# A change to a kernel

A Trainium2 kernel in raw Bass. Each change is traced through the code before it is run; then its result is given, and at the end why.

## The inputs

From the reference program:

~~~python
kernel_name = 'mk_recurrent_d2_jaxref_r8_2af2d1'
~~~

The reference program's inputs, by name, type and shape:

~~~text
L0_attn_x: float32 [8, 512, 128]
L0_attn_Wq: float32 [128, 128]
L0_attn_bq: float32 [128]
L0_attn_Wk: float32 [128, 128]
L0_attn_bk: float32 [128]
L0_attn_Wv: float32 [128, 128]
L0_attn_bv: float32 [128]
L0_attn_Wp: float32 [128, 128]
L0_attn_bp: float32 [128]
L0_ffn_gate_w: float32 [128, 8]
L0_ffn_w_gate: float32 [8, 128, 256]
L0_ffn_w_up: float32 [8, 128, 256]
L0_ffn_w_down: float32 [8, 256, 128]
L0_ffn_ws_gate: float32 [128, 256]
L0_ffn_ws_up: float32 [128, 256]
L0_ffn_ws_down: float32 [256, 128]
L1_attn_Wq: float32 [256, 128]
L1_attn_Wk: float32 [256, 128]
L1_attn_Wv: float32 [128, 128]
L1_attn_Wo: float32 [128, 128]
L1_ffn_cn_w1: float32 [128, 128]
L1_ffn_cn_b1: float32 [128]
L1_ffn_cn_w2: float32 [128, 64]
L1_ffn_cn_b2: float32 [64]
L1_ffn_cn_w3: float32 [64, 32]
L1_ffn_cn_b3: float32 [32]
L1_ffn_cn_w4: float32 [32, 1]
L1_ffn_cn_b4: float32 [1]
L1_ffn_gc_w1: float32 [128, 64]
L1_ffn_gc_b1: float32 [64]
L1_ffn_gc_w2: float32 [64, 32]
L1_ffn_gc_b2: float32 [32]
L1_ffn_gc_w3: float32 [32, 1]
L1_ffn_gc_b3: float32 [1]
L1_ffn_adaptive_range: float32 [1]
~~~

## The kernel

This version passes the check below. Parts that the changes do not touch are left out, as marked.

~~~python
from contextlib import ExitStack
import numpy as np
import concourse.bass as bass
from concourse import mybir
F32 = mybir.dt.float32
BF16 = mybir.dt.bfloat16
F32R = mybir.dt.float32r
U32 = mybir.dt.uint32
ALU = mybir.AluOpType
ACT = mybir.ActivationFunctionType
AX_X = mybir.AxisListType.X
P = 128
C = 128
B, T = 8, 512
TT = T // P
NT = B * TT
H, DH = 16, 8
DQ1 = 16
GH = 4
NG = H // GH
STRIP = P // GH
NCOMP = C + H
STEPS = NG * TT
PAIRS = ((0, 0), (0, 1), (1, 0), (1, 1), (0, 2), (2, 0))
KROWS = 96
# ... lines 26 to 28 left out
EXPERTS, DFF = 8, 256
CHUNKS = DFF // P
EPS_L1 = 1e-12
def wait(engine, semaphore, count):
    if isinstance(count, int) and count <= 0:
        return
    engine.wait_ge(semaphore, count)
def shape_constants():
    ident = np.eye(P, dtype=np.float32)
# ... lines 38 to 62 left out
CONST_COLS = 3 * P + NG * NCOMP + P + EXPERTS * EXPERTS
def build_program(nc, io):
    with ExitStack() as whole:
        def keep(name, shape, dt=F32):
            return whole.enter_context(nc.sbuf_tensor(name, shape, dt))
        S = {}
        S["bank"] = [whole.enter_context(nc.psum_tensor(f"bank{i}", [P, T], F32)) for i in range(2)]
        S["quad"] = whole.enter_context(nc.psum_tensor("quad", [P, 4, T], F32))
        S["av"] = whole.enter_context(nc.psum_tensor("av", [P, T], F32))
        S["misc"] = whole.enter_context(nc.psum_tensor("misc", [P, T], F32))
# ... lines 73 to 80 left out
        S["wT"] = keep("wT", [C, 4 * C])
        S["bqk"] = keep("bqk", [C, 2])
        S["bv"] = keep("bv", [C, 1])
        S["bp"] = keep("bp", [P, C])
        S["w1T"] = keep("w1T", [C, 6 * C])
        for name, a, b in (("wq1T", 0, 2), ("wk1T", 2, 4), ("wv1T", 4, 5), ("wo1T", 5, 6)):
            S[name] = S["w1T"][:, a * C:b * C]
        S["gate"] = keep("gate", [C, EXPERTS])
        S["route"] = keep("route", [P, NT, EXPERTS])
        S["qs"] = [keep(f"q_stack{i}", [P, H, T], BF16) for i in range(2)]
# ... lines 91 to 198 stand in the diff
        def sb(name, shape, dt=F32):
            return ctx.enter_context(nc.sbuf_tensor(f"{tag}_{name}", shape, dt))
        def sem(name):
            return ctx.enter_context(nc.semaphore(f"{tag}_{name}"))
        xc = sb("normalised", [P, NT, C])
        stats = sb("stats", [P, NT, 6])
        mean_var = sb("mean_var", [P, NT, 2])
        vare = sb("vare", [P, NT])
        std = sb("std", [P, NT])
        rstd = sb("rstd", [P, NT])
        measured = sem("measured")
        joined = sem("joined")
        shifted = sem("shifted")
        rooted = sem("rooted")
        inverted = sem("inverted")
        scaled = sem("scaled")
        turned = sem("turned")
        stored = sem("stored")
        block = ctx.enter_context(nc.Block())
# ... lines 218 to 220 left out
        def _(dve):
            for c in range(B + 1):
                if c < B:
                    if loaded is not None:
                        dve.wait_ge(loaded[c], 16)
                    for t in range(TT * c, TT * (c + 1)):
                        last = dve.bn_stats(out=stats[:, t, :], in_=x[:, t, :])
                    last.then_inc(measured, 1)
                if c >= 1:
                    dve.wait_ge(rooted, c)
                    dve.reciprocal(rstd[:, tiles(c - 1)], std[:, tiles(c - 1)]).then_inc(inverted, 1)
                if c < B:
                    dve.wait_ge(measured, c + 1)
                    for t in range(TT * c, TT * (c + 1)):
                        last = dve.bn_aggr(out=mean_var[:, t, :], in_=stats[:, t, :])
                    last.then_inc(joined, 1)
                    dve.wait_ge(joined, c + 1)
                    dve.tensor_scalar(vare[:, tiles(c)], mean_var[:, tiles(c), 1], EPS_LN, None, ALU.add).then_inc(shifted, 1)
                if c >= 1:
                    dve.wait_ge(inverted, c)
                    for t in range(TT * (c - 1), TT * c):
                        last = dve.tensor_scalar(xc[:, t, :], x[:, t, :], mean_var[:, t, 0:1], rstd[:, t:t + 1],
                                                 ALU.subtract, ALU.mult)
                    last.then_inc(scaled, 1)
        @block.scalar
        def _(act):
            def store(c):
                act.wait_ge(turned, c + 1)
                act.activation(xnT[:, T * c:T * (c + 1)], S["bank"][c % 2][:, :], ACT.Copy).then_inc(stored, 1)
            for c in range(B):
                act.wait_ge(shifted, c + 1)
                act.activation(std[:, tiles(c)], vare[:, tiles(c)], ACT.Sqrt).then_inc(rooted, 1)
                if c >= 2:
                    store(c - 2)
            store(B - 2)
            store(B - 1)
        @block.tensor
        def _(pe):
            for c in range(B):
                pe.wait_ge(scaled, c + 1)
                if c >= 2:
                    pe.wait_ge(stored, c - 1)
                for t in range(TT):
                    last = pe.transpose(S["bank"][c % 2][:, t * P:(t + 1) * P], xc[:, TT * c + t, :], S["ident"])
                last.then_inc(turned, 1)
def attention0(nc, io, S):
    scale = DH ** -0.5
    with ExitStack() as ctx:
        def sb(name, shape, dt=F32):
            return ctx.enter_context(nc.sbuf_tensor("a0_" + name, shape, dt))
        def sem(name):
            return ctx.enter_context(nc.semaphore("a0_" + name))
        full = [sb(f"full{i}", [P, T]) for i in range(2)]
        parts = [sb(f"parts{i}", [P, 2, T], F32R) for i in range(2)]
        qs, ks = ([S[name][i // 2][:, 8 * (i % 2):8 * (i % 2) + 8, :].rearrange("p h t -> p (h t)").bitcast(F32)
                   .rearrange("p (c t) -> p c t", c=NG) for i in range(4)] for name in ("qs", "ks"))
        va = [sb(f"va{i}", [P, TT, H, STRIP]) for i in range(2)]
        probs = sb("probs", [P, 8, T])
        osb = [sb(f"osb{i}", [P, 2, T]) for i in range(2)]
        nmax = [sb(f"nmax{i}", [P, P]) for i in range(2)]
        nparts = sb("nparts", [DQ1, 2, P], F32R)
        rden = sb("rden", [P, 2, 2, H])
        yn = sb("yn", [P, TT, C])
# ... lines 284 to 291 stand in the diff
                        .rearrange("p (t e j) -> p t e j", e=E, j=E) for i in range(2))
        stats = sb("stats", [P, NT, 6])
        mean_var = sb("mean_var", [P, NT, 2])
        vare, std, rstd = sb("vare", [P, NT]), sb("std", [P, NT]), sb("rstd", [P, NT])
        measured, joined, varied, rooted = sem("measured"), sem("joined"), sem("varied"), sem("rooted")
        inverted, scaled, ln_turned, ln_stored = sem("inverted"), sem("scaled"), sem("ln_turned"), sem("ln_stored")
        written = sem("written")
        high, split_q, split_k = sem("high"), sem("split_q"), sem("split_k")
# ... lines 300 to 302 left out
        col_mm, col_free = sem("col_mm"), sem("col_free")
        n_high = sem("n_high")
        av_mm, o_read = sem("av_mm"), sem("o_read")
        gate_mm, bias_mm, bias_done = sem("gate_mm"), sem("bias_mm"), sem("bias_done")
# ... lines 307 to 310 left out
        av = S["av"]
        wT = S["wT"]
        score_banks = (S["bank"][0], S["bank"][1], S["misc"])
        block = ctx.enter_context(nc.Block())
# ... lines 315 to 324 left out
        for s in range(-AHEAD, LAST):
# ... lines 326 to 331 left out
            if s >= 16 and s % 16 == 6:
                units.append(("proj", s // 16 - 1, 0))
            if (s + AHEAD) % TT == 0 and TT <= s + AHEAD <= LAST:
                units.append(("turn", (s + AHEAD) // TT - 1, 0))
        units += [("gather", B - 1, 0), ("gather", B - 1, 1), ("proj", B - 1, 0)]
        row_no = {u: n for n, u in enumerate(units)}
        cols = [("qk", 0, 0), ("qk", 0, 1), ("v", 0, 0), ("qk", 1, 0), ("qk", 1, 1)]
        for s in range(LAST):
            b, t = s // 16, s % 16
# ... lines 341 to 348 stand in the diff
        col_no = {u: n for n, u in enumerate(cols)}
        def row_slot(n):
            return S["quad"][:, 2 * (n % 2):2 * (n % 2) + 2, :]
        def col_bank(n):
            return score_banks[n % 3]
        def tiles(c):
            return slice(TT * c, TT * (c + 1))
        @block.sync
        def _(sp):
            def spread(b, op):
                wait(sp, (split_q, split_k)[op], b + 1)
# ... lines 360 to 368 stand in the diff
                    src = S["spread"][b % 2][op].rearrange("r n (d c) t -> (r n d) (c t)", d=DH)
                    sp.dma_start(dst[b % 4].rearrange("p c t -> p (c t)"), src).then_inc(stacked[b % 2], 16)
            def max_rows(quad):
                b, c = quad // NG, quad % NG
                wait(sp, row_free, row_no["turn", quad, 0] + 1)
                for i in range(2):
                    for j in range(GH):
# ... lines 376 to 392 stand in the diff
            def split_one(b, op, done):
                f, pt = full[op], parts[op]
                wait(pool, col_free, col_no["qk", b, op] + 1)
# ... lines 396 to 403 stand in the diff
                pool.wait_ge(zeroed, i + 1)
                pool.memset(va[i][:, :, 0::2, DH:DH + 1], 1.0)
# ... lines 406 to 411 stand in the diff
        @block.tensor
        def _(pe):
            def q_k(b, op):
                n = col_no["qk", b, op]
                wait(pe, col_free, n - 2)
                pe.matmul(col_bank(n)[:, :], wT[:, op * C:(op + 1) * C], S["xnT"][:, T * b:T * (b + 1)], start=True, stop=True)\
                  .then_inc(col_mm, 1)
            def values(b):
                n = col_no["v", b, 0]
                wait(pe, col_free, n - 2)
                for t in range(TT):
# ... lines 423 to 430 stand in the diff
            def output_bias():
                pe.matmul(S["quad"][:, 2, 0:C], S["bv"][:, 0:1].broadcast_to([C, P]), wT[:, 3 * C:4 * C],
                          start=True, stop=True).then_inc(bias_mm, 1)
            def maxima(m, i):
                n = row_no["max", m, i]
                quad, qt = m // TT, m % TT
                b, c = quad // NG, quad % NG
# ... lines 438 to 446 left out
            def turn(quad):
                n = row_no["turn", quad, 0]
                wait(pe, row_free, max(n - 1, row_no["max", TT * quad + TT - 1, 1] + 1))
                pe.transpose(row_slot(n)[:, 0, 0:P], nmax[quad % 2][:, :], S["ident"]).then_inc(row_mm, 1)
            def score(s, j):
# ... lines 452 to 456 left out
                wait(pe, col_free, n - 2)
# ... lines 458 to 460 left out
            def weigh(s, part):
                b, c, kt = s // 16, s % 16 // TT, s % TT
                if part == 0:
                    wait(pe, col_free, col_no["s", s, GH - 1] + 1)
# ... lines 465 to 485 left out
            def turn_y(b):
                n = col_no["y", b, 0]
                wait(pe, col_free, n - 2)
# ... lines 489 to 492 left out
            def project(b):
                n = row_no["proj", b, 0]
                wait(pe, row_free, n - 1)
                wait(pe, col_free, col_no["y", b, 0] + 1)
                for t in range(TT):
                    last = pe.matmul(row_slot(n)[:, 0, t * P:(t + 1) * P], yT[:, t * P:(t + 1) * P], wT[:, 3 * C:4 * C],
                                     start=True, stop=True)
                last.then_inc(row_mm, 1)
            def turn_x(c):
                pe.wait_ge(scaled, c + 1)
                wait(pe, ln_stored, c - 1)
# ... lines 504 to 523 stand in the diff
                if s + AHEAD == TT:
                    turn(0)
            pe.wait_ge(route_step, 1)
            for s in range(LAST):
# ... lines 528 to 536 left out
                if s + AHEAD < LAST:
                    maxima(s + AHEAD, 1)
                if t in (1, 2) and b >= 1:
# ... lines 540 to 547 stand in the diff
                    values(b + 1)
                if s >= 1:
                    weigh(s - 1, 1)
# ... lines 551 to 558 left out
        @block.scalar
        def _(act):
            def read_qk(b, op):
                n = col_no["qk", b, op]
# ... lines 563 to 568 stand in the diff
                wait(act, col_mm, n + 1)
                if b >= 2:
                    wait(act, av_mm, 16 * (b - 1))
                got = col_bank(n).rearrange("p (t h d) -> p t h d", t=TT, d=DH)
                act.activation(va[b % 2][:, :, 0::2, 0:DH], got[:, :, 0::2, :], ACT.Copy)
                act.activation(va[b % 2][:, :, 1::2, DH + 1:2 * DH + 1], got[:, :, 1::2, :], ACT.Copy).then_inc(col_free, 1)
            def exps(s):
                for j in range(GH):
                    n = col_no["s", s, j]
# ... lines 578 to 580 left out
                    act.activation(probs[:, (GH * s + j) % 8, :], col_bank(n)[:, :], ACT.Exp, scale=scale).then_inc(col_free, 1)
            def read_o(b, half):
# ... lines 583 to 585 left out
                act.activation(osb[b % 2][:, half, :], av[:, :], ACT.Copy).then_inc(o_read, 1)
            def read_y(b):
                n = col_no["y", b, 0]
# ... lines 589 to 591 left out
                act.activation(yT[:, :], col_bank(n)[:, :], ACT.Copy).then_inc(col_free, 1)
            def root(c):
                act.wait_ge(varied, c + 1)
                act.activation(std[:, tiles(c)], vare[:, tiles(c)], ACT.Sqrt).then_inc(rooted, 1)
# ... lines 596 to 602 stand in the diff
            read_qk(0, 1)
            root(2)
            store(1)
# ... lines 606 to 610 left out
                store(c - 2)
            store(B - 2)
            store(B - 1)
# ... lines 614 to 619 stand in the diff
                b, t = s // 16, s % 16
                exps(s)
                if t == 0 and b >= 1:
                    read_o(b - 1, 1)
                if t == 8:
# ... lines 625 to 632 stand in the diff
            read_y(B - 1)
        @block.vector
        def _(dve):
            def normalise(c):
                if c < B:
                    dve.wait_ge(S["x_loaded"][c], 16)
                    for t in range(TT * c, TT * (c + 1)):
                        last = dve.bn_stats(out=stats[:, t, :], in_=x[:, t, :])
                    last.then_inc(measured, 1)
                if c >= 1:
                    dve.wait_ge(rooted, c)
                    dve.reciprocal(rstd[:, tiles(c - 1)], std[:, tiles(c - 1)]).then_inc(inverted, 1)
                if c < B:
                    dve.wait_ge(measured, c + 1)
                    for t in range(TT * c, TT * (c + 1)):
                        last = dve.bn_aggr(out=mean_var[:, t, :], in_=stats[:, t, :])
                    last.then_inc(joined, 1)
                    dve.wait_ge(joined, c + 1)
                    dve.tensor_scalar(vare[:, tiles(c)], mean_var[:, tiles(c), 1], EPS_LN, None, ALU.add).then_inc(varied, 1)
                if c >= 1:
                    dve.wait_ge(inverted, c)
                    for t in range(TT * (c - 1), TT * c):
# ... lines 655 to 667 stand in the diff
                quad, qt = m // TT, m % TT
                at = 2 * TT * (1 - i) + qt
                wait(dve, row_mm, n + 1)
                dve.tensor_reduce(nmax[quad % 2][:, at:at + 2 * TT:TT], row_slot(n)[:, :, :], AX_X, ALU.max, negate=True)\
                   .then_inc(row_free, 1)
            def split_max(quad):
                n = row_no["turn", quad, 0]
                wait(dve, row_mm, n + 1)
                if quad >= 1:
# ... lines 677 to 683 stand in the diff
                wait(dve, row_mm, n + 1)
                m = row_slot(n)[:, 0, 0:2 * NCOMP].rearrange("p (k n) -> p k n", k=2)
                dve.reciprocal(rden[:, u, :, :], m[:, :, C:NCOMP]).then_inc(rec, 1)
                wait(dve, rec, 2 * b + u + 1)
                if u == 0 and b >= 1:
                    wait(dve, col_mm, col_no["y", b - 1, 0] + 1)
                dve.tensor_tensor(yn[:, 2 * u:2 * u + 2, :].rearrange("p k (h d) -> p k h d", d=DH),
                                  m[:, :, 0:C].rearrange("p k (h d) -> p k h d", d=DH),
                                  rden[:, u, :, :, None].broadcast_to([P, 2, H, DH]), ALU.mult).then_inc(row_free, 1)
            def read_s(b):
                n = row_no["proj", b, 0]
                wait(dve, row_mm, n + 1)
                dve.tensor_tensor(S["s"][:, TT * b:TT * (b + 1), :], row_slot(n)[:, 0, :].rearrange("p (t c) -> p t c", t=TT),
                                  S["bp"][:, None, :].broadcast_to([P, TT, C]), ALU.add).then_inc(row_free, 1)
            def over(a):
                return a[:, :, None].broadcast_to([P, NT, E])
            def route_scores():
                dve.wait_ge(gate_mm, 1)
                dve.tensor_copy(logits[:, :, :], av[:, 0:NT * E].rearrange("p (t e) -> p t e", e=E)).then_inc(route_step, 1)
                dve.wait_ge(route_step, 1)
                dve.tensor_reduce(top[:, :], logits[:, :, :], AX_X, ALU.max).then_inc(route_step, 1)
                dve.wait_ge(route_step, 2)
                dve.tensor_tensor(shifted[:, :, :], logits[:, :, :], over(top), ALU.subtract).then_inc(route_step, 1)
            def route_weights():
                dve.wait_ge(r_exponents, 1)
                dve.tensor_reduce(total[:, :], expo[:, :, :], AX_X, ALU.add).then_inc(route_step, 1)
# ... lines 710 to 712 left out
                dve.tensor_tensor(prob[:, :, :], expo[:, :, :], over(inv), ALU.mult).then_inc(route_step, 1)
# ... lines 714 to 720 left out
                dve.tensor_tensor(level[:, :, :, :], level[:, :, :, :], lower, ALU.mult).then_inc(route_step, 1)
# ... lines 722 to 724 left out
                dve.tensor_reduce(rank[:, :, :], level[:, :, :, :], AX_X, ALU.add).then_inc(route_step, 1)
                dve.wait_ge(route_step, 10)
                dve.scalar_tensor_tensor(out=chosen[:, :, :], in0=rank[:, :, :], scalar=1.5, in1=prob[:, :, :],
                                         op0=ALU.is_lt, op1=ALU.mult).then_inc(route_step, 1)
                dve.wait_ge(route_step, 11)
                dve.tensor_reduce(norm[:, :], chosen[:, :, :], AX_X, ALU.add).then_inc(route_step, 1)
                dve.wait_ge(route_step, 12)
                dve.tensor_scalar(floor[:, :], norm[:, :], 1e-20, None, ALU.add).then_inc(route_step, 1)
# ... lines 733 to 735 left out
                dve.tensor_tensor(S["route"][:, :, :], chosen[:, :, :], over(inv), ALU.mult).then_inc(route_step, 1)
            dve.wait_ge(bias_mm, 1)
            dve.tensor_tensor(S["bp"][:, :], S["quad"][:, 2, 0:C], S["bp"][:, :], ALU.add).then_inc(bias_done, 1)
# ... lines 739 to 761 left out
def moe(nc, io, S):
    E = EXPERTS
    UNITS = CHUNKS * (E + 1)
    with ExitStack() as ctx:
        def sb(name, shape, dt=F32):
            return ctx.enter_context(nc.sbuf_tensor("m_" + name, shape, dt))
        def sem(name):
            return ctx.enter_context(nc.semaphore("m_" + name))
# ... lines 770 to 794 left out
        block = ctx.enter_context(nc.Block())
        @block.sync
        def _(sp):
# ... lines 798 to 815 left out
            sp.dma_start(wg[:, 0, :], io["L0_ffn_ws_gate"]).then_inc(weights_in[0], 16)
            load(0, 0)
            sp.dma_start(wu[:, 0, :], io["L0_ffn_ws_up"]).then_inc(weights_in[0], 16)
            sp.dma_start(wd[:, 0, :, :], io["L0_ffn_ws_down"].rearrange("(k p) o -> p k o", p=P)).then_inc(weights_in[0], 16)
            for (a, z), arrived in zip(GROUPS[1:], weights_in[1:]):
                e = slice(a - 1, z - 1)
                sp.dma_start(wg[:, a:z, :], io["L0_ffn_w_gate"][e].rearrange("e c d -> c e d")).then_inc(arrived, 16)
                sp.dma_start(wu[:, a:z, :], io["L0_ffn_w_up"][e].rearrange("e c d -> c e d")).then_inc(arrived, 16)
# ... lines 824 to 835 left out
        def _(pe):
            def gate_up(b, par, u):
                e, k = u // CHUNKS, u % CHUNKS
                cols = slice(k * P, (k + 1) * P)
                wait(pe, silu_done, UNITS * b + u - 1)
                pe.matmul(gate_bank[u % 2][:, :], wg[:, e, cols], xs[par][:, :], start=True, stop=True).then_inc(g_mm, 1)
                wait(pe, h_done, UNITS * b + u - 1)
                pe.matmul(up_bank[:, u % 2, :], wu[:, e, cols], xs[par][:, :], start=True, stop=True).then_inc(u_mm, 1)
            def down(b, par, u):
                e, k = u // CHUNKS, u % CHUNKS
                wait(pe, h_done, UNITS * b + u + 1)
                if k == 0:
                    wait(pe, acc_done, (E + 1) * b + e - 1)
# ... lines 849 to 871 left out
        def _(act):
            def finish(b, par):
                wait(act, acc_done, (E + 1) * (b + 1))
                wait(act, prod_done, b)
                act.activation(gated[:, :, :], acc[par][:, :, :], ACT.Silu).then_inc(out_silu, 1)
            def sequence(b, par, first=False):
                for u in range(UNITS):
                    if u == 4 and not first:
                        finish(b - 1, 1 - par)
                    wait(act, g_mm, UNITS * b + u + 1)
                    wait(act, h_done, UNITS * b + u - 1)
                    act.activation(act_g[u % 2][:, :], gate_bank[u % 2][:, :], ACT.Silu).then_inc(silu_done, 1)
            sequence(0, 0, True)
            sequence(1, 1)
            with act.Fori(1, B // 2) as j:
                for par in range(2):
                    sequence(j * 2 + par, par)
            finish(B - 1, 1)
        @block.vector
        def _(dve):
            def accumulate(b, par, e):
# ... lines 893 to 897 left out
                else:
                    wait(dve, acc_done, (E + 1) * b + e)
                    dve.tensor_tensor(weighed[:, :, :], out, wt[par][:, :, e - 1:e].broadcast_to([P, TT, C]),
                                      ALU.mult).then_inc(weighed_done, 1)
# ... lines 902 to 929 left out
def coupling(nc, io, S):
    CYCLES = 3
    D2, D3 = C // 2, C // 4
    with ExitStack() as ctx:
        def sb(name, shape, dt=F32):
            return ctx.enter_context(nc.sbuf_tensor("c_" + name, shape, dt))
        def sem(name):
            return ctx.enter_context(nc.semaphore("c_" + name))
        out = sb("out", [C, B * T])
        w1, w2, w3, w4 = sb("w1", [C, C]), sb("w2", [C, D2]), sb("w3", [P, D3]), sb("w4", [P, 1])
# ... lines 940 to 950 left out
        gate = [sb(f"gate{i}", [C, T]) for i in range(2)]
        loaded, copied, zeroed = sem("loaded"), sem("copied"), sem("zeroed")
# ... lines 953 to 958 left out
        gated, turned, stored = sem("gated"), sem("turned"), sem("stored")
        bank, quad, misc = S["bank"], S["quad"], S["misc"]
        block = ctx.enter_context(nc.Block())
        B1, B2, B3, B4, G1, G2, G3, AR = range(8)
        def cols(t):
            return slice(T * t, T * (t + 1))
        @block.sync
        def _(sp):
            n = 0
            for dst, name, rows in ((w1, "cn_w1", C), (w2, "cn_w2", C), (w3, "cn_w3", D2), (w4, "cn_w4", D3),
                                    (v1, "gc_w1", C), (v2, "gc_w2", D2), (v3, "gc_w3", D3)):
                if rows < C:
                    sp.wait_ge(zeroed, 1)
                sp.dma_start(dst[0:rows, :], io["L1_ffn_" + name]).then_inc(loaded, 16)
            for k, name, rows in ((B1, "cn_b1", C), (B2, "cn_b2", D2), (B3, "cn_b3", D3), (G1, "gc_b1", D2), (G2, "gc_b2", D3)):
                sp.dma_start(bias[0:rows, k:k + 1], io["L1_ffn_" + name].rearrange("(c o) -> c o", o=1)).then_inc(loaded, 16)
            for k, name in ((B4, "cn_b4"), (G3, "gc_b3"), (AR, "adaptive_range")):
                sp.dma_start(bias[:, k:k + 1], io["L1_ffn_" + name].rearrange("(o c) -> o c", o=1).broadcast_to([P, 1]))\
                  .then_inc(loaded, 16)
        LOADED = 16 * 15
        @block.gpsimd
        def _(pool):
            for n, a in enumerate((w3, w4, v2, v3, bias, g1, g2)):
                last = pool.memset(a[:, :], 0.0)
            last.then_inc(zeroed, 1)
            pool.memset(h2[:, :], 0.0)
            pool.memset(h3[:, :], 0.0).then_inc(prepared, 1)
            for t in range(B):
                pool.tensor_copy(out[:, cols(t)], S["xnT"][:, cols(t)]).then_inc(copied, 1)
# ... lines 988 to 990 left out
        def _(pe):
# ... lines 992 to 1038 left out
        def _(act):
# ... lines 1040 to 1077 left out
        def _(dve):
# ... lines 1079 to 1111 left out
def attention1(nc, io, S):
    with ExitStack() as ctx:
        def sb(name, shape, dt=F32):
            return ctx.enter_context(nc.sbuf_tensor("a1_" + name, shape, dt))
        def sem(name):
            return ctx.enter_context(nc.semaphore("a1_" + name))
        xs = [sb(f"xs{i}", [C, T]) for i in range(2)]
        full = [sb(f"full{i}", [P, T]) for i in range(2)]
        rest = sb("rest", [P, T])
        parts = [sb(f"parts{i}", [P, 3, T], BF16) for i in range(4)]
        qs, ks = [q[0:KROWS] for q in S["qs"]], [k[0:KROWS] for k in S["ks"]]
        va = [sb(f"va{i}", [P, TT, H, STRIP]) for i in range(2)]
        vext = [sb(f"vext{i}", [P, TT, NCOMP]) for i in range(2)]
        probs = sb("probs", [P, 8, T])
# ... lines 1126 to 1128 left out
        yn = sb("yn", [P, TT, C])
# ... lines 1130 to 1144 left out
        quad, av, misc = S["quad"], S["av"], S["bank"][0]
        misc2 = S["bank"][1]
        block = ctx.enter_context(nc.Block())
        STACK = 16 * 2 * len(PAIRS)
        @block.sync
        def _(sp):
# ... lines 1151 to 1174 left out
            def store(b):
                row, summed, before = known(b), known(b + 1), known(16 * b)
# ... lines 1177 to 1210 left out
        def _(pool):
            def split_one(c, k):
                f, r, pt = full[k % 2], rest, parts[k]
                wait(pool, qk_cast, c + 1)
                wait(pool, split, c)
                pool.tensor_tensor(r[:, :], f[:, :], pt[:, 0, :], ALU.subtract).then_inc(rested, 1)
                pool.tensor_tensor(pt[:, 1, :], f[:, :], pt[:, 0, :], ALU.subtract).then_inc(second, 1)
                wait(pool, rested, c + 1)
                wait(pool, second, c + 1)
                pool.tensor_tensor(pt[:, 2, :], r[:, :], pt[:, 1, :], ALU.subtract).then_inc(split, 1)
            for b in range(4):
                for k in range(4):
                    split_one(4 * b + k, k)
            with pool.Fori(1, B // 2 - 1) as j:
                for n in range(2):
                    for k in range(4):
                        split_one(8 * j + (4 * (n + 2) + k), k)
        @block.tensor
        def _(pe):
            def q_k(b, par, k):
                half, op = k // 2, k % 2
                if k == 0:
                    wait(pe, xs_in, 16 * (b + 1))
                w = S["wk1T"] if op else S["wq1T"]
                wait(pe, qk_read, 4 * b + k)
                pe.matmul(misc2[:, :], w[:, half * P:(half + 1) * P], xs[par][:, :], start=True, stop=True).then_inc(qk_mm, 1)
# ... lines 1237 to 1326 left out
        def _(act):
            def read_qk(b, k):
                half, op = k // 2, k % 2
                wait(act, qk_mm, 4 * b + k + 1)
                wait(act, split, 4 * b + k - 1)
                act.activation(full[op][:, :], misc2[:, :], ACT.Copy).then_inc(qk_read, 1)
# ... lines 1333 to 1373 left out
        def _(dve):
# ... lines 1375 to 1449 left out
def kernel(**inputs):
# ... lines 1451 to 1455 left out
    io = {}
    for name, a in arrays.items():
        io[name[3:]] = nc.dram_tensor(name, a.shape, mybir.dt.from_np(a.dtype), kind="ExternalInput").ap()
    io["out"] = nc.dram_tensor("out_0", (B, T, C), F32, kind="ExternalOutput").ap()
# ... lines 1460 to 1462 left out
~~~

## The check

Each version is built for the chip and then run in the instruction-level simulator with its race detector on. The run must end, and the outputs must be finite and agree with the reference within bounds. A version can fail by a data race, a semaphore race, a deadlock, NaN or inf, wrong values, a read of memory that it has not written, or a refusal by the build. The simulator fills memory that was never written with NaN and refuses most reads of bytes that still belong to an earlier tile.

## Change 1, to the kernel above

~~~diff
--- before.py
+++ after.py
@@ -91,108 +91,11 @@
         S["ks"] = [keep(f"k_stack{i}", [P, H, T], BF16) for i in range(2)]
         S["spread"] = [nc.dram_tensor(f"spread{i}", (2, GH, NG, STRIP, T), F32).ap() for i in range(2)]
         S["x_loaded"] = [whole.enter_context(nc.semaphore(f"x_loaded{c}")) for c in range(B)]
-        prepare_weights(nc, io, S)
         attention0(nc, io, S)
         moe(nc, io, S)
         layer_norm(nc, io, S, "ln1", None)
         coupling(nc, io, S)
         attention1(nc, io, S)
-def prepare_weights(nc, io, S):
-    names = ("Wq", "Wk", "Wv", "Wp")
-    with ExitStack() as ctx:
-        def sb(name, shape, dt=F32):
-            return ctx.enter_context(nc.sbuf_tensor(name, shape, dt))
-        def sem(name):
-            return ctx.enter_context(nc.semaphore(name))
-        w = sb("w_raw", [P, 4, C])
-        w1 = sb("w1_raw", [P, 6, C])
-        sign = sb("w_sign", [P, 4, C])
-        diff = sb("w_diff", [P, 4, C])
-        binary = sb("w_bin", [P, 4, C])
-        scaled = sb("w_scaled", [P, 4, C])
-        alpha = sb("w_alpha", [P, 8])
-        loaded = sem("w_loaded")
-        loaded1 = sem("w1_loaded")
-        small = sem("w_small_loaded")
-        signed = sem("w_signed")
-        summed = sem("w_summed")
-        meaned = sem("w_meaned")
-        differed = sem("w_differed")
-        rebuilt = sem("w_rebuilt")
-        multiplied = sem("w_multiplied")
-        turned = sem("w_turned")
-        copied = sem("w_copied")
-        cleared = sem("w_stacks_cleared")
-        block = ctx.enter_context(nc.Block())
-        @block.sync
-        def _(sp):
-            sp.dma_start(S["const"][:, :], io["shape_constants"][:, 0:CONST_COLS]).then_inc(loaded, 16)
-            for n, name in enumerate(names):
-                if n >= 2:
-                    sp.dma_start(w[:, n, :], io["L0_attn_" + name]).then_inc(loaded, 32)
-                    continue
-                for f in range(GH):
-                    rows = slice(STRIP * f, STRIP * (f + 1))
-                    sp.dma_start(w[rows, n, :], io["L0_attn_" + name][rows, :].rearrange("(h d) c -> d h c", d=DH))\
-                      .then_inc(loaded, 16)
-                    sp.dma_start(S["bqk"][rows, n:n + 1],
-                                 io["L0_attn_bq" if n == 0 else "L0_attn_bk"][rows].rearrange("(h d o) -> d h o", d=DH, o=1),
-                                 allow_slow_non_contiguous=True)\
-                      .then_inc(small, 16)
-            sp.dma_start(S["gate"][:, :], io["L0_ffn_gate_w"]).then_inc(small, 16)
-            sp.dma_start(S["bv"][:, :], io["L0_attn_bv"].rearrange("(c o) -> c o", o=1)).then_inc(small, 16)
-            sp.dma_start(S["bp"][:, :], io["L0_attn_bp"].rearrange("(o c) -> o c", o=1).broadcast_to([P, C])).then_inc(small, 16)
-            for n, name in enumerate(("Wq", "Wk")):
-                for k in range(2):
-                    src = io["L1_attn_" + name][k * P:(k + 1) * P, :].rearrange("(h d) c -> d h c", d=DQ1)
-                    sp.dma_start(w1[:, 2 * n + k, :], src).then_inc(loaded1, 16)
-            for n, name in enumerate(("Wv", "Wo")):
-                sp.dma_start(w1[:, 4 + n, :], io["L1_attn_" + name]).then_inc(loaded1, 16)
-            xv = io["L0_attn_x"].rearrange("b (t p) c -> b p t c", p=P)
-            for c in range(B):
-                sp.dma_start(S["x"][:, TT * c:TT * (c + 1), :], xv[c]).then_inc(S["x_loaded"][c], 16)
-            sp.wait_ge(cleared, 2)
-            for spread in S["spread"]:
-                for op in range(2):
-                    sp.dma_start(spread[op, :, NG - 1], S["ks"][0][:, 0:2, :].rearrange("p h t -> p (h t)").bitcast(F32)).then_inc(small, 16)
-            sp.wait_ge(small, 16 * 15)
-        @block.gpsimd
-        def _(pool):
-            for tensor in S["ks"]:
-                pool.memset(tensor[:, :, :].bitcast(F32), 1.0).then_inc(cleared, 1)
-        @block.scalar
-        def _(act):
-            act.wait_ge(loaded, 16 * 13)
-            act.activation(sign[:, :, :], w[:, :, :], ACT.Sign).then_inc(signed, 1)
-            act.wait_ge(turned, 1)
-            act.activation(S["w1T"][:, 0:T], S["quad"][:, 0, :], ACT.Copy)
-            act.activation(S["w1T"][:, T:], S["quad"][:, 1, 0:2 * P], ACT.Copy)
-            act.wait_ge(turned, 2)
-            act.activation(S["wT"][:, :], S["misc"][:, :], ACT.Copy).then_inc(copied, 1)
-        @block.vector
-        def _(dve):
-            dve.wait_ge(loaded, 16 * 13)
-            dve.tensor_reduce(alpha[:, 0:4], w[:, :, :], AX_X, ALU.add, apply_absolute_value=True).then_inc(summed, 1)
-            dve.wait_ge(signed, 1)
-            dve.tensor_tensor(diff[:, :, :], sign[:, :, :], w[:, :, :], ALU.subtract).then_inc(differed, 1)
-            dve.wait_ge(summed, 1)
-            dve.tensor_scalar(alpha[:, 4:8], alpha[:, 0:4], 1.0 / C, None, ALU.mult).then_inc(meaned, 1)
-            dve.wait_ge(differed, 1)
-            dve.tensor_tensor(binary[:, :, :], w[:, :, :], diff[:, :, :], ALU.add).then_inc(rebuilt, 1)
-            dve.wait_ge(rebuilt, 1)
-            dve.wait_ge(meaned, 1)
-            dve.tensor_tensor(scaled[:, :, :], binary[:, :, :], alpha[:, 4:8, None].broadcast_to([P, 4, C]), ALU.mult).then_inc(multiplied, 1)
-        @block.tensor
-        def _(pe):
-            pe.wait_ge(loaded, 16 * 13)
-            pe.wait_ge(loaded1, 16 * 6)
-            for n in range(6):
-                last = pe.transpose(S["quad"][:, n // 4, (n % 4) * P:(n % 4 + 1) * P], w1[:, n, :], S["ident"])
-            last.then_inc(turned, 1)
-            pe.wait_ge(multiplied, 1)
-            for n in range(4):
-                last = pe.transpose(S["misc"][:, n * P:(n + 1) * P], scaled[:, n, :], S["ident"])
-            last.then_inc(turned, 1)
 def layer_norm(nc, io, S, tag, loaded):
     x, xnT = S["x"], S["xnT"]
     with ExitStack() as ctx:
@@ -284,8 +187,20 @@
         yT = sb("yT", [C, T])
         E = EXPERTS
         logits = sb("logits", [P, NT, E])
-        shifted, expo, prob, rank, chosen = (sb(n, [P, NT, E]) for n in ("shifted", "expo", "prob", "rank", "chosen"))
+        shifted, expo = (sb(n, [P, NT, E]) for n in ("shifted", "expo"))
+        prob, rank, chosen = (full[i // 2][:, NT * E * (i % 2):NT * E * (i % 2 + 1)].rearrange("p (t e) -> p t e", e=E) for i in range(3))
         top, total, inv, norm, floor = (sb(n, [P, NT]) for n in ("top", "total", "inv", "norm", "floor"))
+        w, sign, diff, binary, weights = (probs[:, n, :].rearrange("p (n c) -> p n c", n=4) for n in range(5))
+        w1 = probs[:, 5:7, :].rearrange("p n t -> p (n t)").rearrange("p (n c) -> p n c", c=C)
+        alpha = sb("alpha", [P, 8])
+        biases, laid = sb("biases", [1, 2, C]), sb("laid", [1, 2, C])
+        laid_out = sem("laid_out")
+        loaded, loaded1, ident_in, small = sem("w_loaded"), sem("w1_loaded"), sem("ident_in"), sem("small_loaded")
+        signed, summed, meaned, differed = sem("signed"), sem("summed"), sem("meaned"), sem("differed")
+        rebuilt, multiplied, w_turned, w_copied = sem("rebuilt"), sem("multiplied"), sem("w_turned"), sem("w_copied")
+        w1_turned, w1_copied = sem("w1_turned"), sem("w1_copied")
+        qk_bias_mm, qk_bias = sem("qk_bias_mm"), sem("qk_bias")
+        ones_set, ones_in = sem("ones_set"), sem("ones_in")
         x, xnT = S["x"], S["xnT"]
         xc = sb("normalised", [P, NT, C])
         above, level = (xc[:, NT // 2 * i:NT // 2 * (i + 1), :].rearrange("p t c -> p (t c)")
@@ -341,8 +256,8 @@
             cols += [("s", s, j) for j in range(GH)]
             if t == 4 and b >= 1:
                 cols.append(("y", b - 1, 0))
-            if t in (5, 6) and b + 2 < B:
-                cols.append(("qk", b + 2, t - 5))
+            if t in (3, 5) and b + 2 < B:
+                cols.append(("qk", b + 2, t // 2 - 1))
             if t == 9 and b + 1 < B:
                 cols.append(("v", b + 1, 0))
         cols.append(("y", B - 1, 0))
@@ -360,9 +275,11 @@
                 if op == 0:
                     wait(sp, stacked[b % 2], STACK * (b // 2))
                 for n, pair in enumerate(HALVES):
-                    sp.dma_start(S["spread"][b % 2][op, :, n], parts[op][:, pair[op], :].bitcast(F32)).then_inc(written, 16)
+                    sp.dma_start(S["spread"][b % 2][op, :, n].rearrange("r m t -> m r t"), parts[op][:, pair[op], :].bitcast(F32)).then_inc(written, 16)
             def stack(b):
                 wait(sp, written, WRITES * (b + 1))
+                if b == 0:
+                    wait(sp, ones_in, 64)
                 if b >= 4:
                     wait(sp, col_mm, col_no["s", 16 * (b - 4) + 15, GH - 1] + 1)
                 for op, dst in enumerate((qs, ks)):
@@ -376,17 +293,43 @@
                         row = STRIP * j + HROWS + i
                         sp.dma_start(qs[b % 4][row:row + 1, c, :], nparts[TT * j:TT * (j + 1), i, :].bitcast(F32))\
                           .then_inc(rows_in[quad % 2], 16)
+            def small_in(dst, name, pattern, **sizes):
+                sp.dma_start(dst, io["L0_" + name].rearrange(pattern, **sizes)).then_inc(small, 16)
+            xv = io["L0_attn_x"].rearrange("b (t p) c -> b p t c", p=P)
+            for n, name in enumerate(("Wq", "Wk", "Wv", "Wp")):
+                sp.dma_start(w[:, n, :], io["L0_attn_" + name]).then_inc(loaded, 16)
+            sp.dma_start(S["x"][:, 0:TT, :], xv[0]).then_inc(S["x_loaded"][0], 16)
+            sp.dma_start(S["const"][:, :], io["shape_constants"][:, 0:CONST_COLS]).then_inc(ident_in, 16)
+            small_in(biases[:, 0, :], "attn_bq", "(o c) -> o c", o=1)
+            small_in(biases[:, 1, :], "attn_bk", "(o c) -> o c", o=1)
+            for c in range(1, B):
+                sp.dma_start(S["x"][:, TT * c:TT * (c + 1), :], xv[c]).then_inc(S["x_loaded"][c], 16)
+                if c == 1:
+                    sp.dma_start(S["gate"][:, :], io["L0_ffn_gate_w"]).then_inc(small, 16)
+                    small_in(S["bv"][:, :], "attn_bv", "(c o) -> c o", o=1)
+                    sp.dma_start(S["bp"][:, :], io["L0_attn_bp"].rearrange("(o c) -> o c", o=1).broadcast_to([P, C])).then_inc(small, 16)
+            wait(sp, ones_set, 1)
+            for spread_ in S["spread"]:
+                for op in range(2):
+                    sp.dma_start(spread_[op, :, NG - 1].rearrange("r m t -> m r t"), yn[:, :, :].rearrange("p t c -> p (t c)"))\
+                      .then_inc(ones_in, 16)
             spread(0, 0)
             spread(0, 1)
             stack(0)
+            for n, name in enumerate(("Wq", "Wk")):
+                for k in range(2):
+                    src = io["L1_attn_" + name][k * P:(k + 1) * P, :].rearrange("(h d) c -> d h c", d=DQ1)
+                    sp.dma_start(w1[:, 2 * n + k, :], src).then_inc(loaded1, 16)
+            for n, name in enumerate(("Wv", "Wo")):
+                sp.dma_start(w1[:, 4 + n, :], io["L1_attn_" + name]).then_inc(loaded1, 16)
             sp.dma_start(sel[:, :], io["shape_constants"][:, CONST_COLS:]).then_inc(sel_in, 16)
             for b in range(-1, B):
                 for c in range(NG):
                     if 0 <= NG * b + 2 + c < QUADS:
                         max_rows(NG * b + 2 + c)
-                    if c in (0, 1) and b + 2 < B:
-                        spread(b + 2, c)
-                    if c == 1 and b + 2 < B:
+                    if c == 0 and b + 2 < B:
+                        spread(b + 2, 0)
+                        spread(b + 2, 1)
                         stack(b + 2)
         @block.gpsimd
         def _(pool):
@@ -396,8 +339,13 @@
                 if b >= 1:
                     wait(pool, written, WRITES * b)
                 pool.tensor_copy(pt[:, 0, :], f[:, :]).then_inc(high, 1)
-                wait(pool, high, max(1, 2 * b + op))
+                wait(pool, high, 2 * b + op + 1)
                 pool.tensor_tensor(pt[:, 1, :], f[:, :], pt[:, 0, :], ALU.subtract).then_inc(done, 1)
+            pool.memset(yn[:, :, :], 1.0).then_inc(ones_set, 1)
+            pool.wait_ge(small, 16 * 5)
+            for op in range(2):
+                pool.tensor_copy(laid[:, op, :].rearrange("o (d c r) -> o r c d", d=DH, c=NG),
+                                 biases[:, op, :].rearrange("o (r c d) -> o r c d", r=GH, c=NG)).then_inc(laid_out, 1)
             for i in range(2):
                 pool.memset(va[i][:, :, :, :].bitcast(U32), 0).then_inc(zeroed, 1)
                 pool.memset(nmax[i][:, :], 0.0)
@@ -406,6 +354,7 @@
                 pool.memset(va[i][:, :, 1::2, 2 * DH + 1:2 * DH + 2], 1.0).then_inc(filled, 1)
                 if i == 0:
                     split_one(0, 0, split_q)
+                    split_one(0, 1, split_k)
             for b in range(1, B):
                 split_one(b, 0, split_q)
                 split_one(b, 1, split_k)
@@ -423,8 +372,9 @@
                     last = pe.matmul(col_bank(n)[:, C * t:C * (t + 1)], S["xnT"][:, T * b + t * P:T * b + (t + 1) * P],
                                      wT[:, 2 * C:3 * C], start=True, stop=True)
                 last.then_inc(col_mm, 1)
-            def gates():
-                for t in range(NT):
+            def gates(c):
+                pe.wait_ge(ln_stored, c + 1)
+                for t in range(TT * c, TT * (c + 1)):
                     last = pe.matmul(av[:, EXPERTS * t:EXPERTS * (t + 1)], S["xnT"][:, t * P:(t + 1) * P], S["gate"][:, :],
                                      start=True, stop=True)
                 last.then_inc(gate_mm, 1)
@@ -504,20 +454,38 @@
                 for t in range(TT):
                     last = pe.transpose(S["quad"][:, c % 2, t * P:(t + 1) * P], xc[:, TT * c + t, :], S["ident"])
                 last.then_inc(ln_turned, 1)
+            pe.wait_ge(ident_in, 16)
+            pe.wait_ge(multiplied, 1)
+            for n in range(4):
+                last = pe.transpose(S["misc"][:, n * P:(n + 1) * P], weights[:, n, :], S["ident"])
+            last.then_inc(w_turned, 1)
+            pe.wait_ge(laid_out, 2)
+            for op in range(2):
+                last = pe.matmul(S["quad"][:, 3, op:op + 1], laid[:, op, :],
+                                 S["ident"][0:1, 0:1], start=True, stop=True)
+            last.then_inc(qk_bias_mm, 1)
             turn_x(0)
             turn_x(1)
             pe.wait_ge(ln_stored, 1)
+            pe.wait_ge(w_copied, 1)
             q_k(0, 0)
             q_k(0, 1)
             values(0)
+            output_bias()
             for c in range(2, B):
                 turn_x(c)
-            pe.wait_ge(ln_stored, B)
+                gates(c - 2)
+            gates(B - 2)
+            gates(B - 1)
             q_k(1, 0)
             q_k(1, 1)
-            output_bias()
-            gates()
+            pe.wait_ge(loaded1, 16 * 6)
+            pe.wait_ge(qk_bias, 1)
             pe.wait_ge(bias_done, 1)
+            for n in range(6):
+                last = pe.transpose(S["quad"][:, 2 + n // 4, (n % 4) * P:(n % 4 + 1) * P], w1[:, n, :], S["ident"])
+            last.then_inc(w1_turned, 1)
+            pe.wait_ge(w1_copied, 1)
             for s in range(-AHEAD, 0):
                 maxima(s + AHEAD, 0)
                 maxima(s + AHEAD, 1)
@@ -540,8 +508,8 @@
                     gather(b - 1, t - 1)
                 if t == 4 and b >= 1:
                     turn_y(b - 1)
-                if t in (5, 6) and b + 2 < B:
-                    q_k(b + 2, t - 5)
+                if t in (3, 5) and b + 2 < B:
+                    q_k(b + 2, t // 2 - 1)
                 if t == 6 and b >= 1:
                     project(b - 1)
                 if t == 9 and b + 1 < B:
@@ -563,6 +531,8 @@
                 wait(act, col_mm, n + 1)
                 if b >= 1:
                     wait(act, (split_q, split_k)[op], b)
+                else:
+                    wait(act, qk_bias, 1)
                 act.activation(full[op][:, :], col_bank(n)[:, :], ACT.Identity, bias=S["bqk"][:, op:op + 1]).then_inc(col_free, 1)
             def read_v(b):
                 n = col_no["v", b, 0]
@@ -596,7 +566,15 @@
             def store(c):
                 act.wait_ge(ln_turned, c + 1)
                 act.activation(xnT[:, T * c:T * (c + 1)], S["quad"][:, c % 2, :], ACT.Copy).then_inc(ln_stored, 1)
+            act.wait_ge(loaded, 16 * 4)
+            act.activation(sign[:, :, :], w[:, :, :], ACT.Sign).then_inc(signed, 1)
             root(0)
+            act.wait_ge(w_turned, 1)
+            for op in range(2):
+                cols_ = slice(op * C, (op + 1) * C)
+                act.activation(wT[:, cols_].rearrange("p (d c r) -> p r c d", d=DH, c=NG),
+                               S["misc"][:, cols_].rearrange("p (r c d) -> p r c d", r=GH, c=NG), ACT.Copy)
+            act.activation(wT[:, 2 * C:4 * C], S["misc"][:, 2 * C:4 * C], ACT.Copy).then_inc(w_copied, 1)
             root(1)
             store(0)
             read_qk(0, 0)
@@ -614,6 +592,9 @@
             act.wait_ge(filled, 2)
             read_qk(1, 0)
             read_qk(1, 1)
+            act.wait_ge(w1_turned, 1)
+            act.activation(S["w1T"][:, 0:T], S["quad"][:, 2, :], ACT.Copy)
+            act.activation(S["w1T"][:, T:], S["quad"][:, 3, 0:2 * P], ACT.Copy).then_inc(w1_copied, 1)
             act.wait_ge(route_step, 3)
             act.activation(expo[:, :, :], shifted[:, :, :], ACT.Exp).then_inc(r_exponents, 1)
             for s in range(LAST):
@@ -625,8 +606,8 @@
                     read_o(b, 0)
                 if t == 4 and b >= 1:
                     read_y(b - 1)
-                if t in (5, 6) and b + 2 < B:
-                    read_qk(b + 2, t - 5)
+                if t in (3, 5) and b + 2 < B:
+                    read_qk(b + 2, t // 2 - 1)
                 if t == 9 and b + 1 < B:
                     read_v(b + 1)
             read_o(B - 1, 1)
@@ -655,13 +636,23 @@
                         last = dve.tensor_scalar(xc[:, t, :], x[:, t, :], mean_var[:, t, 0:1], rstd[:, t:t + 1],
                                                  ALU.subtract, ALU.mult)
                     last.then_inc(scaled, 1)
-            for c in range(B + 1):
+            dve.wait_ge(loaded, 16 * 4)
+            dve.tensor_reduce(alpha[:, 0:4], w[:, :, :], AX_X, ALU.add, apply_absolute_value=True).then_inc(summed, 1)
+            dve.wait_ge(signed, 1)
+            dve.tensor_tensor(diff[:, :, :], sign[:, :, :], w[:, :, :], ALU.subtract).then_inc(differed, 1)
+            dve.wait_ge(summed, 1)
+            dve.tensor_scalar(alpha[:, 4:8], alpha[:, 0:4], 1.0 / C, None, ALU.mult).then_inc(meaned, 1)
+            dve.wait_ge(differed, 1)
+            dve.tensor_tensor(binary[:, :, :], w[:, :, :], diff[:, :, :], ALU.add).then_inc(rebuilt, 1)
+            dve.wait_ge(rebuilt, 1)
+            dve.wait_ge(meaned, 1)
+            dve.tensor_tensor(weights[:, :, :], binary[:, :, :], alpha[:, 4:8, None].broadcast_to([P, 4, C]), ALU.mult)\
+               .then_inc(multiplied, 1)
+            normalise(0)
+            dve.wait_ge(qk_bias_mm, 1)
+            dve.tensor_copy(S["bqk"][:, :], S["quad"][:, 3, 0:2]).then_inc(qk_bias, 1)
+            for c in range(1, B + 1):
                 normalise(c)
-                if c == 3:
-                    wait(dve, col_free, col_no["qk", 0, 1] + 1)
-                    dve.tensor_copy(parts[1][:, 0, :], full[1][:, :]).then_inc(n_high, 1)
-                    dve.wait_ge(n_high, 1)
-                    dve.tensor_tensor(parts[1][:, 1, :], full[1][:, :], parts[1][:, 0, :], ALU.subtract).then_inc(split_k, 1)
             dve.wait_ge(filled, 2)
             def maxima(m, i):
                 n = row_no["max", m, i]
@@ -677,7 +668,7 @@
                     wait(dve, rows_in[(quad - 1) % 2], ROWS * ((quad - 1) // 2 + 1))
                 m = row_slot(n)[0:DQ1, 0, 0:P]
                 dve.tensor_copy(nparts[:, 0, :], m).then_inc(n_high, 1)
-                wait(dve, n_high, quad + 2)
+                wait(dve, n_high, quad + 1)
                 dve.tensor_tensor(nparts[:, 1, :], m, nparts[:, 0, :], ALU.subtract).then_inc(row_free, 1)
             def divide(b, u):
                 n = row_no["gather", b, u]
~~~

### Trace

1. Hunks, in order.
 - `prepare_weights` and its block are removed.
 - `prob, rank, chosen` become views of `full`. The weight buffers `w` to `weights` and `w1` become views of `probs[:, 0:7]`. `alpha`, `biases`, `laid` and about twenty semaphores are new.
 - `cols`: qk moves from t 5,6 to t 3,5, and PE and ACT get the same change.
 - `spread` writes DRAM in "m r t" order, and `stack(0)` waits `ones_in`.
 - Sync: all loads move here, ones come from `yn`, and both spreads and the stack sit at c == 0.
 - Pool: `yn` memset, `laid`, `split_one(0, 1)`, and the `high` count.
 - PE: `gates(c)` runs per chunk; weight and bias matmuls; w1 transposes in quad banks 2 and 3.
 - ACT: Sign, permuted wT copies, w1T copies, `qk_bias` wait.
 - DVE: weight arithmetic, `bqk` copy, the (0,1) split removed, `n_high` count `quad + 1`.

2. Space. Gone are three tiles of 32*8*4 = 1024 bytes. Added are 32 + 1024 + 1024 bytes, so the allocation shrinks. The `w1` view has 2*512/128 = 8 columns of C, and n reaches 5. The views of `full` are 256 columns each out of 512.

3. Is the weight permutation consistent? The old row was r*32 + d*4 + c, from the "(h d) c -> d h c" load. The new wT column is "(d c r)" = d*16 + c*4 + r, fed from "(r c d)". The spread target "r m t -> m r t" with m = d*4 + c takes row m*4 + r = d*16 + c*4 + r. `laid` uses the same "(d c r)" from "(r c d)". The values land in the same DRAM cells as before, so `stack` reads the same layout.

4. Is the bias path legal and ordered? `small` receives five DMAs (bq, bk, gate, bv, bp), so 16*5 = 80 is the exact total. Pool then fills `laid`, PE waits `laid_out` 2, and the K=1 matmuls write quad bank 3 columns 0 and 1. The second `start=True` clears bits and not data, as the Trainium skill's PSUM page states. DVE copies after `qk_bias_mm`, and `read_qk(0, ...)` waits `qk_bias`. The same chain orders `gate` and `bv` before PE reads them, and `bp` before DVE reads it through `bias_mm`.

5. The reused `probs`. `weights` is read by PE before `w_turned`. The sign, w, diff and binary reads all precede `multiplied`. `w1` is read before `w1_turned`. ACT waits both before `exps(0)`, which is the first printed overwrite. The loads into `w1` complete at `loaded1` 96, which PE waits for.

6. PSUM banks. `misc` takes the four transposes, and PE waits `w_copied` before column 2 (`values(0)`) reuses it. `turn_x` uses quad banks 0 and 1, and `output_bias` bank 2. The w1 transposes into banks 2 and 3 come after `qk_bias` and `bias_done`; the maxima come after `w1_copied`. The last of ACT's copies carries the increment, and ScalarE's queue is strict FIFO per the Trainium skill's PSUM page.

7. Removed waits on ones and the stacks. `yn` is filled at `ones_set`, and four DMAs give `ones_in` 64 before `stack(0)`. Every row of each stack is written by "(r n d) (c t)", 4*4*8 = 128 rows. The first `divide` writes `yn` only after scores that depend on `stack(0)`, hence after the ones DMAs have ended.

8. Counters. Pool raises `high` to 1 for (0,0), 2 for (0,1) and 3 for (1,0), equal to 2*b + op + 1. `split_k` reaches 1 from Pool. DVE no longer raises `n_high` for the split, so quad 0 needs 1 = `quad + 1`.

9. Can the start deadlock? ACT runs Sign, then root(0), which needs `varied` 1 from normalise(0). DVE then waits `qk_bias_mm`, which needs `multiplied`, `ident_in` and `laid_out` only. normalise(1) needs `rooted` 1. PE's turn_x(1) needs normalise(2), hence root(1), which ACT issues before `read_qk(0, 0)`. In the middle, turn_x(4) waits `ln_stored` 3 and then gates(2) waits 3 as well. The last `gates(7)` waits 8. No cycle appears.

10. Can the new sync order block the main loop? For b = 0: `max_rows(2)`, both spreads, `stack(2)`, then `max_rows(3)`. The prologue prints only `turn(0)` at s + AHEAD == 4, so AHEAD looks to lie between 5 and 8. Turn 2 then falls at s = 4 to 7. The q_k units at s = 3 and 5 are not behind `max_rows(3)`, which is first needed at s = 12. At the last trip, b + 2 < B stops the spreads, so this does not jam.

11. Does `route_scores` still see complete gates? Formerly one increment followed all 32 matmuls. Now each `gates(c)` raises `gate_mm`, up to 8, while DVE still has `dve.wait_ge(gate_mm, 1)`. That wait alone covers only t 0 to 3 of `av`, and `bias_mm` no longer comes after the gates. What could close it is a preceding DVE wait on `row_mm`, because PE issues every `gates` before its first `maxima`, and matmuls complete in program order. The call site lies in left-out lines 739 to 761. PE's `pe.wait_ge(route_step, 1)` sits after the prologue maxima, which fits a DVE that reduces the prologue before the routing scores but does not prove it.

12. Does `prob` in `full[0]` collide with `read_qk` or Pool's split? The last qk is b = 7, at s = 83 and 85. A `route_weights` call that comes behind a wait for the stack of b = 7 is ordered through the stacks. This call site is also left out. `shifted` and `expo`, which are live early, kept their own tiles, which agrees with a late call for the other three.

13. Weighing. All printed counts, permutations, banks and engine operands close. The two open places depend on unseen call sites: the `av` read behind `gate_mm` 1 and the views of `full`. The riskiest is the `av` read, closed only if a `row_mm` wait, as in `wait(dve, row_mm, n + 1)` of the maxima, precedes it on DVE. If it does not, the first failure would be a data race on `av`. No certain fault follows from the printed lines, so a narrow pass is forecast.

Verdict before the run: it passes the check (chance of passing: 56 in 100).

### Result

The version failed with a data race.

~~~text
PsumBankConflict: PSUM bank conflict (core 0): DVE READ(av) and the earlier PE WRITE(av) both use PSUM bank 6, partitions 0-31, and nothing orders them: the earlier instruction is PE instruction #58 and engine DVE is only synchronized with PE instructions through #41.
Prior Instruction I-644 :  PE Matmult wait:S[a0_ln_stored]>=5 out=[dt.float32@av_set+128:[[512, 128], [1, 8]]] in=[dt.float32@gate_set:[[8, 128], [1, 8]], dt.float32@xnT_set+2048:[[4096, 128], [1, 128]]] start_tensor_calc=True stop_tensor_calc=True tile_size=(128, 128) tile_position=(0, 0) 
Current Instruction I-5503 : DVE TensorCopy wait:S[a0_gate_mm]>=1 out=[dt.float32@a0_logits_set:[[256, 128], [1, 256]]] in=[dt.float32@av_set:[[512, 128], [1, 256]]]  update:S[a0_route_step]++1
~~~

## Trying a fix

Step 11 found this. The PE write at `av_set+128`, `ln_stored` 5, is the t = 16 matmul of `gates(4)`, PE #58; DVE waits for `gate_mm` 1 and is synchronized only through #41. `TensorCopy` reads all 256 columns, so it must wait for all B increments.

~~~diff
--- before.py
+++ after.py
@@ -690,5 +690,5 @@
                 return a[:, :, None].broadcast_to([P, NT, E])
             def route_scores():
-                dve.wait_ge(gate_mm, 1)
+                dve.wait_ge(gate_mm, B)
                 dve.tensor_copy(logits[:, :, :], av[:, 0:NT * E].rearrange("p (t e) -> p t e", e=E)).then_inc(route_step, 1)
                 dve.wait_ge(route_step, 1)
~~~

`gates` is called once for each of the eight chunks, so `gate_mm` reaches B = 8 after the last matmul into `av`, and the copy then follows them all. Those calls need `normalise(8)`, `root(7)` and `store(7)`, none of which needs `route_step`, so no cycle is added. No space changes. The remaining risk is the `full` views of step 12, whose call site is left out and which this race could have hidden; a pass remains likely. Chance of passing: 86 in 100.

The patched version passed the check.

The run confirms that all eight increments of `gate_mm` order the copy after the writes to `av`; the patched version was not run on a chip. The patch cures the fault and adds no more order than the 256-column read needs. It gives up no part of the change: `gates(c)` still runs per chunk. The passing run also reported nothing on the `full` views. No other printed wait on `gate_mm` needs mending.

## Why change 1 failed

The rule is that a wait for a count covers only the increments up to that count, and every byte that the reader touches must lie behind one of them or be ordered in another way. Before change 1 a single increment followed all 32 gate matmuls, so a wait for 1 covered the whole read.

The result on a chip could be wrong too (not run): the Trainium skill's PSUM page says a TensorE write and a VectorE read that touch one bank and quadrant at the same time raise `PSUM_COLLISION`, and the read mostly gets wrong data; columns not yet written would also be stale.

The trace in hindsight. Step 11 reached the place and the arithmetic, then let a conjectured `row_mm` wait keep the fault open, and step 13 forecast a pass. Step 13's claim that all printed counts close is false of `dve.wait_ge(gate_mm, 1)`. The printed wait on `gate_mm` was short by seven increments, and no printed line was shown to supply the rest. The place of `pe.wait_ge(route_step, 1)` was taken as fitting a late copy, though it bounds PE and orders nothing before DVE's copy. The message shows that DVE had no such order.

Step 11 also says `bias_mm` "no longer comes after the gates". It never did: the old order was `output_bias()` and then `gates()`, and the old protection was the single increment after the whole loop.

Step 12's doubt about `prob` in `full[0]` concerns lines that the patched version keeps unchanged, and that version passed.

To carry over. When one loop with a single trailing increment is split into several calls that each increment, recount every wait on that semaphore against all the bytes its reader touches, and in PSUM against every write of the other engine to the same bank and quadrant; a wait left at 1 by itself covers only the first call, and any other order that is to cover the rest has to be shown.
